# A change to a kernel

A Trainium2 kernel in raw Bass. Each change is traced through the code before it is run; then its result is given, and at the end why.

## The inputs

From the reference program:

~~~python
kernel_name = 'mk_flamingo_gated_d1_seqx_r4_fb8cf6'
~~~

The reference program's inputs, by name, type and shape:

~~~text
x: float32 [16, 256, 512]
ctx_2048: float32 [16, 256, 512]
g_xattn: float32 [1]
g_ffn: float32 [1]
L0_xattn_ssm_kernel: float32 [32, 512]
L0_xattn_D: float32 [32]
L0_ffn_conv_w: float32 [512, 2]
L0_ffn_Wq: float32 [512, 256]
L0_ffn_Wk: float32 [512, 256]
L0_ffn_Wv: float32 [512, 512]
L0_ffn_Wg: float32 [512, 512]
L0_ffn_router_w: float32 [16, 32, 2]
L0_ffn_Wout: float32 [512, 512]
~~~

## The kernel

This version passes the check below. Parts that the changes do not touch are left out, as marked.

~~~python
from contextlib import ExitStack
import numpy as np
import concourse.bass as bass
from concourse import mybir
ALU = mybir.AluOpType
ACT = mybir.ActivationFunctionType
F32 = mybir.dt.float32
F32R = mybir.dt.float32r
AX_X = mybir.AxisListType.X
P = 128
EPS = 1e-5
C_ID, C_MASK, C_RANK, C_COS, C_SIN, C_COLS = 0, 128, 256, 384, 400, 416
def view(ap, dims):
    return bass.AP(tensor=ap.tensor, offset=ap.offset, ap=[ap.ap[0]] + dims)
def can_wait(value):
    return not isinstance(value, int) or value > 0
def flamingo_gated_layer(nc, x, ctx_t, g_xattn, g_ffn, ssm_kernel, ssm_D, conv_w, Wq, Wk, Wv, Wg,
                         router_w, Wout, consts, out):
    NB, ROWS, L = x.shape
    HD = NB // 2
    NH = ROWS // HD
    CH = L // P
    RH, HDV, RATIO = router_w.shape
    DK = Wq.shape[1]
    HDK = DK // RH
    DV = Wv.shape[1]
    NROT = HD // 2
    PAIRS = RH // 2
    FULL = NROT * HD * NB
    HALF = HD // 2 * NB
    EXT = (HD + NROT) * NB
    ROW = HD * NB
    K0, LOG0 = DK, 2 * DK
    V0 = LOG0 + RH
    G0 = V0 + DV
    PROJ = G0 + DV
    xg = x.rearrange("b (h j) l -> h j b l", j=HD)
    og = out.rearrange("b (h j) l -> h j b l", j=HD)
    taps_dram = nc.dram_tensor("taps_dram", (NH, 2, P + L), F32, kind="Internal")
    with ExitStack() as stack:
        def sb(name, *free):
            return stack.enter_context(nc.sbuf_tensor(name, [P, *free], F32))
        def parts(name, *free):
            return [stack.enter_context(nc.sbuf_tensor(f"{name}_{k}", [P, *free], F32R)) for k in ("high", "low")]
        def setup_sb(name, *free):
            return setup.enter_context(nc.sbuf_tensor(name, [P, *free], F32))
        def sem(name):
            return stack.enter_context(nc.semaphore(name))
        const = sb("const", C_COLS)
        w_all_p = parts("w_all", CH, PROJ)
# ... lines 51 to 68 left out
        kv_pair = stack.enter_context(nc.sbuf_tensor("kv_pair", [P, 2, 2, CH, FULL + HALF], F32R))
        kv_p = [kv_pair[:, k, :, :, :] for k in range(2)]
        y_last = sb("y_last", CH, HALF)
        toep = stack.enter_context(nc.sbuf_tensor("toep", [P, 2, 2, L], F32R))
        z_terms = sb("z_terms", CH, 8 * ROW)
        x2 = sb("x2", 4, L)
        stats2 = sb("stats2", 6)
# ... lines 76 to 78 left out
        nmu2 = sb("nmu2", 1)
        nmr2 = sb("nmr2", 1)
        z = sb("z", L)
        ad = sb("ad", RH)
        u = sb("u", RH)
        sel = sb("sel", 2, RH, RATIO)
        th = sb("th", RH)
        th1 = sb("th1", RH)
        rth1 = sb("rth1", RH)
        ratio = sb("ratio", RH)
        eps_w = sb("eps_w", RH)
        o_var = sb("o_var", RH)
        o_ve = sb("o_ve", RH)
        o_rstd = sb("o_rstd", RH)
        setup = ExitStack()
        w_all = setup_sb("w_all", CH, PROJ)
        w_out = setup_sb("w_out", CH, L)
        w_tmp = z_terms[:, :, 0:DV]
        router = setup_sb("router", RH * HDV, RATIO)
        router_d = setup_sb("router_d", RH * HDV)
        taps = setup_sb("taps", P + L)
        taps_p = setup.enter_context(nc.sbuf_tensor("taps_p", [P, 2, P + L], F32R))
        setup.close()
        y_raw = sb("y_raw", CH, P)
        qk_sb = sb("qk_sb", 2 * RH, HDK)
        rot_a = sb("rot_a", 2 * RH, HDK)
        rot_b = sb("rot_b", 2 * RH, HDK)
        v_sb = sb("v_sb", DV)
        gate_sb = sb("gate_sb", DV)
        qke = sb("qke", 2 * RH, RATIO * HDK)
        qeT = sb("qeT", CH, P)
        keT = sb("keT", CH, P)
        att = sb("att", CH, CH, P)
        o_sq = sb("o_sq", RH, HDV)
        oT = sb("oT", CH, P)
        gated = sb("gated", DV)
        out_sb = sb("out_sb", 2, L)
        yT_p = parts("yT", CH, P)
        gatedT_p = parts("gatedT", CH, P)
        bank = [stack.enter_context(nc.psum_tensor(f"bank{i}", [P, 512], F32)) for i in range(8)]
        ident = const[:, C_ID:C_ID + P]
        mask = const[:, C_MASK:C_MASK + P]
        rank = const[:, C_RANK:C_RANK + P]
        s_taps_in, s_taps_out, s_consts, s_gates, s_wv, s_weights, s_wout = (
            sem(n) for n in ("s_taps_in", "s_taps_out", "s_consts", "s_gates", "s_wv", "s_weights", "s_wout"))
        s_x = [sem(f"s_x{i}") for i in range(2)]
        s_kx = [sem(f"s_kx{i}") for i in range(2)]
        s_toep = [sem(f"s_toep{i}") for i in range(2)]
        s_stored = [sem(f"s_stored{i}") for i in range(2)]
        taps_zero, taps_high, taps_ready, gates_ready, wout_ready = (
            sem("taps_zero"), sem("taps_high"), sem("taps_ready"), sem("gates_ready"), sem("wout_ready"))
        w_step, w_centred, w_high, w_ready, half_ready = (
            sem("w_step"), sem("w_centred"), sem("w_high"), sem("w_ready"), sem("half_ready"))
        conv_last_ps, last_copied, last_added = sem("conv_last_ps"), sem("last_copied"), sem("last_added")
        gatedT_ps, zT_ps, out_ps, logit_ps, q_ps, v_ps, g_ps, cnt_ps = (
            sem(n) for n in ("gatedT_ps", "zT_ps", "out_ps", "logit_ps", "q_ps", "v_ps", "g_ps", "cnt_ps"))
        conv_ps = [sem(f"conv_ps{i}") for i in range(CH)]
        qeT_ps, keT_ps, qT_ps, xo_ps, oT_ps, o_ps = (
            sem(n) for n in ("qeT_ps", "keT_ps", "qT_ps", "xo_ps", "oT_ps", "o_ps"))
        attn_ps = [sem(f"attn_ps{i}") for i in range(CH)]
        gatedT_high, y_cur, y_ready, th_ready, qk_copied, v_copied, gate_ready = (
            sem(n) for n in ("gatedT_high", "y_cur", "y_ready", "th_ready", "qk_copied", "v_copied", "gate_ready"))
        qeT_sb, keT_sb, qx_ready, oT_sb, o_squared = (
            sem(n) for n in ("qeT_sb", "keT_sb", "qx_ready", "oT_sb", "o_squared"))
        y_high = sem("y_high")
        kv_high = [sem(f"kv_high{i}") for i in range(CH)]
        kv_made = [sem(f"kv_made{i}") for i in range(CH)]
        rot_prod, rot_ready, rstd1_ready, rstd2_ready, o_rstd_ready = (
            sem(n) for n in ("rot_prod", "rot_ready", "rstd1_ready", "rstd2_ready", "o_rstd_ready"))
        kv_ready = [sem(f"kv_ready{i}") for i in range(CH)]
        mul_done = [sem(f"mul_done{i}") for i in range(CH)]
        mask_done = [sem(f"mask_done{i}") for i in range(CH)]
        y_low, gatedT_ready = sem("y_low"), sem("gatedT_ready")
        sum_done = [sem(f"sum_done{i}") for i in range(CH)]
# ... lines 153 to 159 left out
        FIRST, LAST = -2, NH
        def run(eng, step):
            def peeled(h):
                step(h // 2, h % 2, h % 4, 0 <= h - 1, 0 <= h < NH, 0 <= h + 1 < NH, h + 2 < NH)
            for h in range(FIRST, LAST + 1):
                peeled(h)
        SCORE_BANKS = (2, 4, 5, 3)
        PASSES = ((0, 0), (0, 1), (1, 0))
        block = stack.enter_context(nc.Block())
        @block.sync
        def _(eng):
            eng.dma_start(taps[0:NH, P:P + L], ssm_kernel).then_inc(s_taps_in, 16)
            eng.dma_start(d_tap[0:NH, :], ssm_D.rearrange("(h a) -> h a", a=1)).then_inc(s_taps_in, 16)
            eng.dma_start(kx[:, 0, :, :], ctx_t[0]).then_inc(s_kx[0], 16)
# ... lines 174 to 176 left out
            eng.wait_ge(taps_ready, 2)
            eng.dma_start(taps_dram.ap(), taps_p[0:NH, :, :].bitcast(F32)).then_inc(s_taps_out, 16)
            eng.wait_ge(s_taps_out, 16)
            def toeplitz(p, h):
                src = taps_dram.ap()[h, 0, :]
                src = bass.AP(tensor=src.tensor, offset=src.offset + 1, ap=[[1, P], [P + L, 2], [1, L]])
                eng.dma_start(toep[:, p, :, :].bitcast(F32), src).then_inc(s_toep[p], 16)
            def step(t, p, q, tail, back, front, pre):
                h = 2 * t + p
                if pre:
                    if not (isinstance(h, int) and h < -1):
                        if can_wait(h + 1):
                            eng.wait_ge(x2_ready, h + 1)
# ... lines 190 to 195 left out
                    if can_wait(h + 2):
                        eng.wait_ge(kv_made[CH - 1], h + 2)
                    eng.dma_start(kx[:, 1 - p, :, :], ctx_t[h + 3]).then_inc(s_kx[1 - p], 16)
                if tail:
                    eng.wait_ge(out_ready, h)
                    eng.dma_start(og[h - 1], out_sb[:, 1 - p, :]).then_inc(s_stored[1 - p], 16)
            run(eng, step)
            for p in range(2):
                eng.wait_ge(s_stored[p], 16 * (NH // 2))
        @block.tensor
        def _(eng):
            def transpose4(dst, src, last):
                for c in range(CH):
                    ins = nc.tensor.transpose(dst[:, c * P:(c + 1) * P], src(c), ident)
                ins.then_inc(last, 1)
            def add_transposed(h1):
                for c in range(CH):
                    eng.wait_ge(sum_done[max(c, 1)], h1 + 1)
                    for i in range(NROT):
                        ins = nc.tensor.matmul(bank[2][:, c * P:(c + 1) * P], z_terms[:, c, i * ROW:(i + 1) * ROW], ident,
                                               is_transpose=True, start=(c == 0 and i == 0), stop=(i == NROT - 1),
                                               skip_group_check=True)
                ins.then_inc(xo_ps, 1)
            def conv(p, lc, h1):
                for mc in range(lc + 1):
                    if lc == mc:
                        eng.wait_ge(kv_ready[mc], h1 + 1)
                    for i, (a, b) in enumerate(PASSES):
                        ins = nc.tensor.matmul(bank[lc % 2][:, :], toep[:, 1 - p, a, (lc - mc) * P:(lc - mc + 1) * P],
                                               kv_p[b][:, 1 - p, mc, 0:FULL],
                                               start=(mc == 0 and i == 0), stop=(mc == lc and i == len(PASSES) - 1))
                        if mc == lc and i == len(PASSES) - 1:
                            ins.then_inc(conv_ps[lc], 1)
            def conv_last(p, h1):
                eng.wait_ge(kv_ready[CH - 1], h1 + 1)
                both = bank[2][:, :].rearrange("p (k n) -> p k n", k=2)
                for diag in range(CH):
                    taps_block = slice(diag * P, (diag + 1) * P)
                    nc.tensor.matmul(both[:, :, diag * HALF:CH * HALF], toep[:, 1 - p, 0, taps_block],
                                     kv_pair[:, :, 1 - p, 0:CH - diag, FULL:FULL + HALF],
                                     start=(diag == 0), stop=False, skip_group_check=True)
                    ins = nc.tensor.matmul(both[:, 0, diag * HALF:CH * HALF], toep[:, 1 - p, 1, taps_block],
                                           kv_pair[:, 0, 1 - p, 0:CH - diag, FULL:FULL + HALF],
                                           start=False, stop=(diag == CH - 1), skip_group_check=True)
                ins.then_inc(conv_last_ps, 1)
            def project(dst, src_p, w_p, c0, cols, done, low_ready, value, passes=range(len(PASSES))):
                for i in passes:
                    a, b = PASSES[i]
                    if a == 1:
                        eng.wait_ge(low_ready, value)
                    for c in range(CH):
                        ins = nc.tensor.matmul(dst[:, 0:cols], src_p[a][:, c, :], w_p[b][:, c, c0:c0 + cols],
                                               start=(i == 0 and c == 0), stop=(i == len(PASSES) - 1 and c == CH - 1))
                        if i == len(PASSES) - 1 and c == CH - 1:
                            ins.then_inc(done, 1)
            eng.wait_ge(s_consts, 16)
            def step(t, p, q, tail, back, front, pre):
                h = 2 * t + p
                def attention_output():
                    for r in range(CH):
                        eng.wait_ge(mask_done[r], h)
                    eng.wait_ge(v_copied, h)
                    for c in range(CH):
                        for r in range(CH):
                            i = CH * c + r
                            ins = nc.tensor.matmul(bank[4][r * HDV:(r + 1) * HDV, c * P:(c + 1) * P],
                                                   v_sb[:, i * HDV:(i + 1) * HDV], att[:, r, c, :], start=True, stop=True)
                    ins.then_inc(oT_ps, 1)
                def scores():
                    eng.wait_ge(qeT_sb, h + 1)
# ... lines 266 to 270 left out
                    for c in range(CH):
                        for r in range(CH):
# ... lines 273 to 275 left out
                            if c == CH - 1:
                                ins.then_inc(attn_ps[r], 1)
                if back:
                    eng.wait_ge(z_ready, h + 1)
# ... lines 280 to 282 left out
                if front:
                    eng.wait_ge(s_toep[1 - p], 16 * (t + p + 1))
                    if can_wait(h + 1):
                        eng.wait_ge(mul_done[2], h + 1)
                    conv(p, 0, h + 1)
                    if can_wait(h + 1):
                        eng.wait_ge(mul_done[3], h + 1)
                    conv(p, 1, h + 1)
                if tail:
                    attention_output()
                if front:
                    eng.wait_ge(mul_done[0], h + 2)
                    conv(p, 2, h + 1)
                if tail:
# ... lines 297 to 304 left out
                if back:
                    if isinstance(h, int) and h == 0:
                        eng.wait_ge(w_ready, CH)
                    eng.wait_ge(y_high, h + 1)
                    if can_wait(h):
                        eng.wait_ge(mask_done[3], h)
                    project(bank[3], yT_p, w_all_p, 0, DK, q_ps, y_low, h + 1, passes=(0, 1))
                    if can_wait(h - 1):
                        eng.wait_ge(out_ready, h - 1)
                    project(bank[6], yT_p, w_all_p, K0, DK + RH, logit_ps, y_low, h + 1, passes=(0, 1))
                    project(bank[3], yT_p, w_all_p, 0, DK, q_ps, y_low, h + 1, passes=(2,))
                    project(bank[6], yT_p, w_all_p, K0, DK + RH, logit_ps, y_low, h + 1, passes=(2,))
                if front:
                    eng.wait_ge(mul_done[1], h + 2)
                    conv(p, 3, h + 1)
                if back:
                    eng.wait_ge(u_ready, h + 1)
                    eng.wait_ge(qk_copied, h + 1)
                    nc.tensor.matmul(bank[6][:, 0:RH], rank, u[:, :], start=True, stop=True).then_inc(cnt_ps, 1)
                if pre:
                    eng.wait_ge(qn_ready, h + 3)
                    if front:
                        eng.wait_ge(mul_last, h + 2)
                    transpose4(bank[2], lambda c: qn[:, c * P:(c + 1) * P], qT_ps)
                if back:
                    if can_wait(h):
                        eng.wait_ge(o_normed, h)
                    project(bank[4], yT_p, w_all_p, V0, DV, v_ps, y_low, h + 1)
                if tail:
                    eng.wait_ge(gated_ready, h)
                    if back:
                        eng.wait_ge(y_conv, h + 1)
                    else:
                        eng.wait_ge(keT_sb, h)
                    transpose4(bank[7], lambda c: gated[:, c * P:(c + 1) * P], gatedT_ps)
                if front:
                    if pre:
                        eng.wait_ge(qx_ready, h + 3)
                    add_transposed(h + 1)
                if back:
                    if can_wait(h):
                        eng.wait_ge(mask_done[2], h)
                    project(bank[5], yT_p, w_all_p, G0, DV, g_ps, y_low, h + 1)
                    eng.wait_ge(qke_ready, h + 1)
                    transpose4(bank[3], lambda c: qke[:, 4 * c:4 * c + 4, :], qeT_ps)
                    if tail:
                        eng.wait_ge(gatedT_ready, h)
                    transpose4(bank[7], lambda c: qke[:, RH + 4 * c:RH + 4 * c + 4, :], keT_ps)
                if tail:
                    if isinstance(h, int) and h == 1:
                        eng.wait_ge(w_ready, CH + 1)
                    eng.wait_ge(gatedT_high, h)
                    if back:
                        eng.wait_ge(ratio_ready, h + 1)
                    else:
                        eng.wait_ge(out_ready, h - 1)
                    project(bank[6], gatedT_p, w_out_p, 0, L, out_ps, gatedT_ready, h)
                if back:
                    scores()
            run(eng, step)
        @block.scalar
        def _(eng):
# ... lines 367 to 374 left out
            def weights_high(c):
                if c == 0:
                    eng.wait_ge(s_weights, 48)
                    eng.wait_ge(w_centred, 1)
                eng.activation(w_all_p[0][:, c, :], w_all[:, c, :], ACT.Copy).then_inc(w_high, 1)
            def output_weights_high():
                eng.wait_ge(s_wout, 16)
                eng.wait_ge(gates_ready, 1)
                eng.activation(w_out[:, :, :], w_out[:, :, :], ACT.Copy, scale=gates[:, 1:2]).then_inc(wout_ready, 1)
                eng.wait_ge(wout_ready, 1)
                eng.activation(w_out_p[0][:, :, :], w_out[:, :, :], ACT.Copy).then_inc(w_high, 1)
            def extend(dst, src, done):
                psum = src[:, :].rearrange("p (c n) -> p c n", c=CH)
                eng.activation(dst[:, :, 0:ROW], psum, ACT.Copy)
                eng.activation(dst[:, :, ROW:EXT], psum[:, :, 0:EXT - ROW], ACT.Copy).then_inc(done, 1)
            eng.wait_ge(taps_zero, 2)
            eng.activation(taps_p[0:NH, 0, :], taps[0:NH, :], ACT.Copy).then_inc(taps_high, 1)
            def kv_round(p, c, h2):
                eng.wait_ge(kv_made[c], h2 + 1)
                if can_wait(h2 - 1):
                    eng.wait_ge(conv_ps[CH - 1], h2 - 1)
                    eng.wait_ge(conv_last_ps, h2 - 1)
                eng.activation(kv_p[0][:, p, c, :], kv[:, c % 2, :], ACT.Copy).then_inc(kv_high[c], 1)
            def step(t, p, q, tail, back, front, pre):
# ... lines 399 to 403 left out
                if back:
# ... lines 405 to 409 left out
                    for c in range(CH):
                        ins = eng.activation(y_raw[:, c, :], bank[7][:, c * P:(c + 1) * P], ACT.Copy,
                                             scale=w_conv[:, c, 1:2])
                    ins.then_inc(y_cur, 1)
                if pre:
                    kv_round(p, 0, h + 2)
# ... lines 416 to 429 left out
                if back:
                    eng.wait_ge(y_conv, h + 1)
                    if can_wait(h):
                        eng.wait_ge(g_ps, h)
                    eng.activation(yT_p[0][:, :, :], y_raw[:, :, :], ACT.Silu).then_inc(y_high, 1)
                    eng.wait_ge(y_high, h + 1)
                    eng.activation(y_raw[:, :, :], y_raw[:, :, :], ACT.Silu).then_inc(y_ready, 1)
                if tail:
                    eng.wait_ge(o_ps, h)
# ... lines 439 to 457 left out
                if back:
# ... lines 459 to 472 left out
                    eng.activation(th1[:, :], th[:, :], ACT.Copy, bias=1.0).then_inc(th1_ready, 1)
                if pre:
                    eng.wait_ge(rstd1_ready, h + 3)
                    eng.activation(nmr1[:, :], nmu1[:, :], ACT.Copy, scale=rstd1[:, 0:1]).then_inc(nmr1_ready, 1)
# ... lines 477 to 482 left out
                    if can_wait(h + 1):
                        eng.wait_ge(mul_last, h + 1)
                        eng.wait_ge(mul_done[CH - 1], h + 1)
                    extend(qx[:, p, :, :], bank[2], qx_ready)
                if back:
                    eng.wait_ge(v_ps, h + 1)
                    if can_wait(h):
                        eng.wait_ge(oT_ps, h)
                    eng.activation(v_sb[:, :], bank[4][:, :], ACT.Copy).then_inc(v_copied, 1)
                if tail:
                    eng.wait_ge(gatedT_ps, h)
                    if can_wait(h - 1):
                        eng.wait_ge(out_ps, h - 1)
                    eng.activation(gatedT_p[0][:, :, :], bank[7][:, :].rearrange("p (c n) -> p c n", c=CH), ACT.Copy
                                   ).then_inc(gatedT_high, 1)
                if pre:
                    kv_round(p, 2, h + 2)
                    kv_round(p, 3, h + 2)
                if back:
                    eng.wait_ge(g_ps, h + 1)
                    if can_wait(h):
                        eng.wait_ge(gated_ready, h)
                    eng.activation(gate_sb[:, :], bank[5][:, :], ACT.Silu).then_inc(gate_ready, 1)
                if back:
                    eng.wait_ge(qeT_ps, h + 1)
                    if can_wait(h):
                        for r in range(CH):
                            eng.wait_ge(attn_ps[r], h)
                    eng.activation(qeT[:, :, :], bank[3][:, :].rearrange("p (c n) -> p c n", c=CH), ACT.Copy
                                   ).then_inc(qeT_sb, 1)
                    eng.wait_ge(keT_ps, h + 1)
                    eng.activation(keT[:, :, :], bank[7][:, :].rearrange("p (c n) -> p c n", c=CH), ACT.Copy
                                   ).then_inc(keT_sb, 1)
                if front:
                    eng.wait_ge(rstd2_ready, h + 2)
                    eng.activation(nmr2[:, :], nmu2[:, :], ACT.Copy, scale=rstd2[:, 0:1]).then_inc(nmr2_ready, 1)
                    if can_wait(h + 1):
                        eng.wait_ge(zT_ps, h + 1)
                    eng.wait_ge(nmr2_ready, h + 2)
                    eng.activation(z[:, :], x2[:, (q + 1) % 4, :], ACT.Identity, scale=rstd2[:, 0:1], bias=nmr2[:, 0:1]
                                   ).then_inc(z_ready, 1)
            run(eng, step)
        @block.gpsimd
        def _(eng):
            eng.memset(minus_half[:, :], -0.5).then_inc(half_ready, 1)
            eng.wait_ge(half_ready, 1)
            eng.wait_ge(s_consts, 16)
            def products(t, p, c, h2):
                if c == 0:
                    eng.wait_ge(s_kx[p], 16 * (t + 2))
                if c >= 2:
                    eng.wait_ge(kv_ready[c - 2], h2 + 1)
                elif can_wait(h2):
                    eng.wait_ge(kv_ready[c + 2], h2)
                eng.tensor_tensor(view(kv[:, c % 2, 0:FULL], [[ROW, NROT], [1, ROW]]),
                                  view(kx[:, p, c, 0:ROW], [[0, NROT], [1, ROW]]),
                                  view(kx[:, p, c, 0:ROW], [[NB, NROT], [1, ROW]]), ALU.mult)
                eng.tensor_tensor(kv[:, c % 2, FULL:FULL + HALF], kx[:, p, c, 0:HALF],
                                  kx[:, p, c, HALF:2 * HALF], ALU.mult).then_inc(kv_made[c], 1)
            def kv_rest(p, c, h2):
                eng.wait_ge(kv_high[c], h2 + 1)
                eng.tensor_tensor(kv_p[1][:, p, c, :], kv[:, c % 2, :], kv_p[0][:, p, c, :].bitcast(F32), ALU.subtract
                                  ).then_inc(kv_ready[c], 1)
            def rsqrt(dst, src, n, ready, value, done):
                eng.wait_ge(ready, value)
                eng.tensor_tensor(dst[:, 0:n], src[:, 0:n], minus_half[:, 0:n], ALU.pow).then_inc(done, 1)
            def step(t, p, q, tail, back, front, pre):
                h = 2 * t + p
                if pre:
# ... lines 552 to 559 left out
                if back:
# ... lines 561 to 566 left out
                    for a in range(2):
                        s = const[:, C_SIN + a * hf:C_SIN + a * hf + 1]
                        eng.tensor_tensor(rot_b[:, :, a * hf:(a + 1) * hf], qk_sb[:, :, (1 - a) * hf:(2 - a) * hf],
                                          view(s, [[0, 2 * RH], [1, hf]]), ALU.mult).then_inc(rot_prod, 1)
                    eng.wait_ge(rot_prod, 3 * h + 3)
                    eng.tensor_tensor(rot_a[:, :, :], rot_a[:, :, :], rot_b[:, :, :], ALU.add).then_inc(rot_ready, 1)
                if pre:
                    products(t, p, 2, h + 2)
# ... lines 575 to 582 left out
        def _(eng):
            eng.memset(taps[0:NH, 0:P], 0.0).then_inc(taps_zero, 1)
            eng.wait_ge(s_taps_in, 32)
            eng.tensor_tensor(taps[0:NH, P:P + 1], taps[0:NH, P:P + 1], d_tap[0:NH, :], ALU.add).then_inc(taps_zero, 1)
            eng.memset(u[:, :], 0.0).then_inc(taps_ready, 1)
            eng.wait_ge(taps_high, 1)
            eng.tensor_tensor(taps_p[0:NH, 1, :], taps[0:NH, :], taps_p[0:NH, 0, :].bitcast(F32), ALU.subtract
                              ).then_inc(taps_ready, 1)
            def prepare_weights():
                wv = w_all[:, :, V0:V0 + DV]
                eng.wait_ge(s_wv, 32)
                eng.tensor_tensor(router_d[:, :], router[:, :, 1], router[:, :, 0], ALU.subtract).then_inc(w_step, 1)
                eng.wait_ge(w_step, 1)
                eng.tensor_tensor(w_tmp, wv, view(router_d[:, 0:1], [[0, CH], [1, DV]]), ALU.mult
                                  ).then_inc(w_step, 1)
                eng.wait_ge(w_step, 2)
                for c in range(CH):
                    eng.tensor_reduce(w_all[:, c, LOG0:LOG0 + RH],
                                  w_tmp[:, c, :].rearrange("p (h v) -> p h v", v=HDV), AX_X, ALU.add
                                      ).then_inc(w_step, 1)
                for c in range(CH):
                    eng.tensor_reduce(w_mean[:, c, :], wv[:, c, :].rearrange("p (h v) -> p h v", v=HDV), AX_X, ALU.add
                                      ).then_inc(w_step, 1)
                eng.wait_ge(w_step, 2 + 2 * CH)
                eng.tensor_scalar(w_mean[:, :, :], w_mean[:, :, :], 1.0 / HDV, None, ALU.mult).then_inc(w_step, 1)
                eng.wait_ge(w_step, 3 + 2 * CH)
                for c in range(CH):
                    per_head = wv[:, c, :].rearrange("p (h v) -> p h v", v=HDV)
                    ins = eng.tensor_tensor(per_head, per_head, view(w_mean[:, c, 0:1], [[1, RH], [0, HDV]]), ALU.subtract)
                ins.then_inc(w_centred, 1)
            def weights_low(c):
                eng.wait_ge(w_high, c + 1)
                eng.tensor_tensor(w_all_p[1][:, c, :], w_all[:, c, :], w_all_p[0][:, c, :].bitcast(F32), ALU.subtract
                                  ).then_inc(w_ready, 1)
            def output_weights_low():
                eng.wait_ge(w_high, CH + 1)
                eng.tensor_tensor(w_out_p[1][:, :, :], w_out[:, :, :], w_out_p[0][:, :, :].bitcast(F32), ALU.subtract
                                  ).then_inc(w_ready, 1)
            def multiply(p, lc, h1):
                eng.wait_ge(conv_ps[lc], h1 + 1)
                if lc == 0:
                    eng.wait_ge(qx_ready, h1 + 1)
                    if can_wait(h1):
                        eng.wait_ge(xo_ps, h1)
                q = qx[:, 1 - p, lc, 0:1]
                y = bank[lc % 2]
                eng.tensor_tensor(view(z_terms[:, lc, 0:1], [[ROW, NROT], [1, ROW]]),
                                  view(y[:, 0:1], [[ROW, NROT], [1, ROW]]),
                                  view(q, [[NB, NROT], [1, ROW]]), ALU.mult)
                first = 4 * ROW + NB
                eng.tensor_tensor(view(z_terms[:, lc, first:first + 1], [[ROW + NB, NROT - 1], [1, ROW]]),
                                  view(y[:, ROW:ROW + 1], [[ROW, NROT - 1], [1, ROW]]),
                                  view(q, [[0, NROT - 1], [1, ROW]]), ALU.mult).then_inc(mul_done[lc], 1)
            def add_halves(chunks, h1):
                eng.wait_ge(mul_last, h1 + 1)
                eng.wait_ge(mul_done[chunks.stop - 1], h1 + 1)
                half = NROT * ROW
                eng.tensor_tensor(z_terms[:, chunks, 0:half], z_terms[:, chunks, 0:half], z_terms[:, chunks, half:2 * half],
                                  ALU.add).then_inc(sum_done[chunks.stop - 1], 1)
            def mask_scores(r):
                eng.tensor_tensor(att[:, r, :, :], bank[SCORE_BANKS[r]][:, :].rearrange("p (c n) -> p c n", c=CH),
                                  view(mask[:, 0:1], [[0, CH], [1, P]]), ALU.mult).then_inc(mask_done[r], 1)
            def expand():
                eng.tensor_tensor(view(qke[:, 0, 0:1], [[RATIO * HDK, 2 * RH], [HDK, RATIO], [1, HDK]]),
                                  view(rot_a[:, 0, 0:1], [[HDK, 2 * RH], [0, RATIO], [1, HDK]]),
                                  view(sel[:, 0, 0, 0:1], [[RATIO, 2 * RH], [1, RATIO], [0, HDK]]),
                                  ALU.mult).then_inc(qke_ready, 1)
            def multiply_last(p, h1):
                eng.wait_ge(conv_last_ps, h1 + 1)
                both = bank[2][:, :].rearrange("p (k c n) -> p k c n", k=2, c=CH)
                eng.wait_ge(last_copied, h1 + 1)
                eng.tensor_tensor(y_last[:, :, :], both[:, 0, :, :], y_last[:, :, :], ALU.add).then_inc(last_added, 1)
                eng.wait_ge(last_added, h1 + 1)
                y = view(y_last[:, 0, 0:1], [[HALF, CH], [NB, 4], [1, NB]])
                q = qx[:, 1 - p, 0, :]
                a, b = 4 * ROW, 7 * ROW + HALF
                eng.tensor_tensor(view(z_terms[:, 0, a:a + 1], [[8 * ROW, CH], [ROW + NB, 4], [1, NB]]), y,
                                  view(q[:, HALF:HALF + 1], [[EXT, CH], [NB, 4], [1, NB]]), ALU.mult)
                eng.tensor_tensor(view(z_terms[:, 0, b:b + 1], [[8 * ROW, CH], [NB, 4], [1, NB]]), y,
                                  view(q[:, 0:1], [[EXT, CH], [NB, 4], [1, NB]]), ALU.mult).then_inc(mul_last, 1)
            def step(t, p, q, tail, back, front, pre):
                h = 2 * t + p
                setup_step = isinstance(h, int) and h == -1
                if front:
                    multiply(p, 0, h + 1)
                if back:
                    eng.wait_ge(y_cur, h + 1)
                    for c in range(CH):
                        cur = y_raw[:, c, :].rearrange("p (j l) -> p j l", l=NB)[:, :, 1:NB]
                        prev = bank[7][:, c * P:(c + 1) * P].rearrange("p (j l) -> p j l", l=NB)[:, :, 0:NB - 1]
                        ins = eng.scalar_tensor_tensor(out=cur, in0=prev, scalar=w_conv[:, c, 0:1], in1=cur,
                                                       op0=ALU.mult, op1=ALU.add)
                    ins.then_inc(y_conv, 1)
                if front:
                    multiply(p, 1, h + 1)
# ... lines 678 to 684 left out
                if tail:
                    eng.wait_ge(o_squared, h)
                    eng.tensor_reduce(o_var[:, :], o_sq[:, :, :], AX_X, ALU.add).then_inc(o_summed, 1)
                    eng.wait_ge(o_summed, h)
                    eng.wait_ge(eps_ready, h)
                    eng.scalar_tensor_tensor(out=o_ve[:, :], in0=o_var[:, :], scalar=1.0 / HDV, in1=eps_w[:, :],
                                             op0=ALU.mult, op1=ALU.add).then_inc(o_ve_ready, 1)
                if pre:
                    eng.wait_ge(s_x[p], 16 * (t + 2))
                    eng.bn_stats(stats1[:, :], x_in[:, p, :]).then_inc(bn1_done, 1)
# ... lines 695 to 700 left out
                    eng.tensor_scalar(nmu1[:, :], mv1[:, 0:1], -1.0, None, ALU.mult)
                    eng.tensor_scalar(ve1[:, :], mv1[:, 1:2], EPS, None, ALU.add).then_inc(ve1_ready, 1)
                if front:
                    multiply(p, 2, h + 1)
                if front:
                    multiply_last(p, h + 1)
                if back:
                    eng.wait_ge(ad_ready, h + 1)
                    if can_wait(h):
                        eng.wait_ge(cnt_ps, h)
                        eng.wait_ge(qke_ready, h)
                    d = view(bank[6][:, DK:DK + 1], [[0, 2], [1, RH]])
                    eng.tensor_scalar(sel[:, :, :, 0], d, 0.0, None, ALU.is_le)
                    eng.tensor_scalar(sel[:, :, :, 1], d, 0.0, None, ALU.is_gt)
                    eng.tensor_scalar(u[:, :], bank[6][:, DK:DK + RH], 0.0, 0.5, ALU.is_gt, ALU.subtract).then_inc(u_ready, 1)
                if setup_step:
                    weights_low(2)
                if isinstance(h, int) and h == 0:
                    output_weights_low()
                if isinstance(h, int) and h == -2:
                    prepare_weights()
                    weights_low(0)
                if front:
                    add_halves(slice(0, 2), h + 1)
                if tail:
                    eng.wait_ge(o_rstd_ready, h)
                    if can_wait(h - 1):
                        eng.wait_ge(gatedT_ps, h - 1)
                    eng.tensor_tensor(gated[:, :].rearrange("p (a n) -> p a n", n=HDV),
                                      bank[4][:, :].rearrange("p (a n) -> p a n", n=HDV),
                                      view(o_rstd[:, 0:1], [[1, RH], [0, HDV]]), ALU.mult).then_inc(o_normed, 1)
                    eng.wait_ge(o_normed, h)
                    eng.wait_ge(gate_ready, h)
                    eng.tensor_tensor(gated[:, :], gated[:, :], gate_sb[:, :], ALU.mult).then_inc(gated_ready, 1)
                if back:
                    eng.wait_ge(th1_ready, h + 1)
                    eng.reciprocal(rth1[:, :], th1[:, :]).then_inc(rth1_ready, 1)
                if front:
                    multiply(p, 3, h + 1)
                    add_halves(slice(2, 3), h + 1)
                    add_halves(slice(3, 4), h + 1)
                if back:
                    eng.wait_ge(cnt_ps, h + 1)
                    eng.wait_ge(rth1_ready, h + 1)
                    eng.tensor_tensor(ratio[:, :], rth1[:, :], bank[6][:, 0:RH], ALU.mult).then_inc(ratio_ready, 1)
                if tail:
                    eng.wait_ge(gatedT_high, h)
                    eng.tensor_tensor(gatedT_p[1][:, :, :], bank[7][:, :].rearrange("p (c n) -> p c n", c=CH),
                                      gatedT_p[0][:, :, :].bitcast(F32), ALU.subtract).then_inc(gatedT_ready, 1)
                if back:
                    eng.wait_ge(rot_ready, h + 1)
                    if can_wait(h):
                        eng.wait_ge(keT_ps, h)
                        eng.wait_ge(qeT_ps, h)
                    expand()
                if front:
                    eng.wait_ge(xo_ps, h + 2)
                    if isinstance(h, int) and h == -1:
                        eng.wait_ge(gates_ready, 1)
                    eng.scalar_tensor_tensor(out=x2[:, (q + 1) % 4, :], in0=bank[2][:, :], scalar=gates[:, 0:1],
                                             in1=x_in[:, 1 - p, :], op0=ALU.mult, op1=ALU.add).then_inc(x2_ready, 1)
                    eng.wait_ge(x2_ready, h + 2)
                    eng.bn_stats(stats2[:, :], x2[:, (q + 1) % 4, :]).then_inc(bn2_done, 1)
                    eng.wait_ge(bn2_done, h + 2)
                    eng.memset(held[:, :], 0.0)
                    eng.bn_aggr(mv2[:, :], stats2[:, :]).then_inc(mv2_done, 1)
                    eng.wait_ge(mv2_done, h + 2)
                    if can_wait(h + 1):
                        eng.wait_ge(z_ready, h + 1)
                    eng.tensor_scalar(nmu2[:, :], mv2[:, 0:1], -1.0, None, ALU.mult)
                    eng.tensor_scalar(ve2[:, :], mv2[:, 1:2], EPS, None, ALU.add).then_inc(ve2_ready, 1)
                if back:
                    eng.wait_ge(ratio_ready, h + 1)
                    eng.scalar_tensor_tensor(out=eps_w[:, :], in0=ratio[:, :], scalar=4 * EPS, in1=ratio[:, :],
                                             op0=ALU.mult, op1=ALU.mult).then_inc(eps_ready, 1)
                if setup_step:
                    weights_low(3)
                if isinstance(h, int) and h == 0:
                    eng.wait_ge(w_ready, CH + 1)
                if tail:
                    eng.wait_ge(out_ps, h)
                    if not isinstance(h, int) or h >= 3:
                        eng.wait_ge(s_stored[1 - p], 16 * (t + p - 1))
                    eng.tensor_tensor(out_sb[:, 1 - p, :], bank[6][:, :], x2[:, (q - 1) % 4, :], ALU.add
                                      ).then_inc(out_ready, 1)
                if back:
                    for r in range(CH):
                        eng.wait_ge(attn_ps[r], h + 1)
                        if r == 0 and can_wait(h):
                            eng.wait_ge(oT_ps, h)
                        mask_scores(r)
            run(eng, step)
def shape_constants(NB, HDK):
    p = np.arange(P)
    pos = p % NB
    same = (p[:, None] // NB == p[None, :] // NB) & (pos[:, None] <= pos[None, :])
    inv = (np.float32(1.0) / np.float32(10000.0) ** (np.arange(0, HDK, 2, dtype=np.float32) / np.float32(HDK)))
    f = pos[:, None].astype(np.float32) * inv[None, :].astype(np.float32)
    cos, sin = np.cos(f), np.sin(f)
    rank = same + np.diag(pos + 1.0)
    parts = [np.eye(P), same * HDK ** -0.5, rank, cos, cos, -sin, sin]
    return np.concatenate([a.astype(np.float32) for a in parts], axis=1)
_NAMES = ["x", "ctx_2048", "g_xattn", "g_ffn", "L0_xattn_ssm_kernel", "L0_xattn_D", "L0_ffn_conv_w", "L0_ffn_Wq",
          "L0_ffn_Wk", "L0_ffn_Wv", "L0_ffn_Wg", "L0_ffn_router_w", "L0_ffn_Wout"]
def context_columns(ctx, HD, NH):
    NB, ROWS, L = ctx.shape
    a = ctx.reshape(NB, NH, HD, L // P, P)[..., ::-1].transpose(1, 4, 3, 2, 0)
    a = np.concatenate([a, a[:, :, :, :HD // 2]], axis=3)
    return np.ascontiguousarray(a.reshape(NH, P, L // P, (HD + HD // 2) * NB))
def kernel(**inputs):
# ... lines 811 to 814 left out
    for name in _NAMES:
# ... lines 816 to 820 left out
        args.append(nc.dram_tensor(f"in_{name}", a.shape, mybir.dt.from_np(a.dtype), kind="ExternalInput").ap())
    c = shape_constants(inputs["x"].shape[0], inputs["L0_ffn_Wq"].shape[1] // inputs["L0_ffn_router_w"].shape[0])
    arrays["shape_consts"] = c
    args.append(nc.dram_tensor("shape_consts", c.shape, F32, kind="ExternalInput").ap())
    args.append(nc.dram_tensor("out_x", inputs["x"].shape, F32, kind="ExternalOutput").ap())
# ... lines 826 to 829 left out
~~~

## The check

Each version is built for the chip and then run in the instruction-level simulator with its race detector on. The run must end, and the outputs must be finite and agree with the reference within bounds. A version can fail by a data race, a semaphore race, a deadlock, NaN or inf, wrong values, a read of memory that it has not written, or a refusal by the build. The simulator fills memory that was never written with NaN and refuses most reads of bytes that still belong to an earlier tile. The race detector takes semaphore waits and drains, with what follows from them, as order. Queue order serves between TensorE's matmuls and transposes, except in the row-tile case below; on another engine it does not order a compute instruction's write after an earlier compute instruction's read, whatever the distance. It also counts as data races, when nothing orders them, two engines on one PSUM bank and 32-partition quadrant, reads included; two matmuls from different row tiles of one tiling mode into one bank and quadrant; and two Pool instructions in which different Q7 cores both read or both write the same 16 partitions, the cores being counted from each operand's start partition. A wait on an engine's compute instruction covers its earlier compute instructions. Most reads of SBUF or PSUM bytes last written under another tensor's name are refused, padding included.

## Change 1, to the kernel above

~~~diff
--- before.py
+++ after.py
@@ -91,15 +91,17 @@
         o_ve = sb("o_ve", RH)
         o_rstd = sb("o_rstd", RH)
         setup = ExitStack()
+        taps = setup_sb("taps", P + L)
+        taps_p = setup.enter_context(nc.sbuf_tensor("taps_p", [P, 2, P + L], F32R))
         w_all = setup_sb("w_all", CH, PROJ)
         w_out = setup_sb("w_out", CH, L)
         w_tmp = z_terms[:, :, 0:DV]
         router = setup_sb("router", RH * HDV, RATIO)
         router_d = setup_sb("router_d", RH * HDV)
-        taps = setup_sb("taps", P + L)
-        taps_p = setup.enter_context(nc.sbuf_tensor("taps_p", [P, 2, P + L], F32R))
         setup.close()
         y_raw = sb("y_raw", CH, P)
+        z_sum = y_raw
+        yT_p = parts("yT", CH, P)
         qk_sb = sb("qk_sb", 2 * RH, HDK)
         rot_a = sb("rot_a", 2 * RH, HDK)
         rot_b = sb("rot_b", 2 * RH, HDK)
@@ -113,7 +115,6 @@
         oT = sb("oT", CH, P)
         gated = sb("gated", DV)
         out_sb = sb("out_sb", 2, L)
-        yT_p = parts("yT", CH, P)
         gatedT_p = parts("gatedT", CH, P)
         bank = [stack.enter_context(nc.psum_tensor(f"bank{i}", [P, 512], F32)) for i in range(8)]
         ident = const[:, C_ID:C_ID + P]
@@ -208,13 +209,10 @@
                 for c in range(CH):
                     ins = nc.tensor.transpose(dst[:, c * P:(c + 1) * P], src(c), ident)
                 ins.then_inc(last, 1)
-            def add_transposed(h1):
+            def transpose_sums(h1):
                 for c in range(CH):
-                    eng.wait_ge(sum_done[max(c, 1)], h1 + 1)
-                    for i in range(NROT):
-                        ins = nc.tensor.matmul(bank[2][:, c * P:(c + 1) * P], z_terms[:, c, i * ROW:(i + 1) * ROW], ident,
-                                               is_transpose=True, start=(c == 0 and i == 0), stop=(i == NROT - 1),
-                                               skip_group_check=True)
+                    eng.wait_ge(sum_done[c], h1 + 1)
+                    ins = nc.tensor.transpose(bank[2][:, c * P:(c + 1) * P], z_sum[:, c, :], ident)
                 ins.then_inc(xo_ps, 1)
             def conv(p, lc, h1):
                 for mc in range(lc + 1):
@@ -337,14 +335,15 @@
                     else:
                         eng.wait_ge(keT_sb, h)
                     transpose4(bank[7], lambda c: gated[:, c * P:(c + 1) * P], gatedT_ps)
+                if back:
+                    if can_wait(h):
+                        eng.wait_ge(mask_done[2], h)
+                    project(bank[5], yT_p, w_all_p, G0, DV, g_ps, y_low, h + 1)
                 if front:
                     if pre:
                         eng.wait_ge(qx_ready, h + 3)
-                    add_transposed(h + 1)
-                if back:
-                    if can_wait(h):
-                        eng.wait_ge(mask_done[2], h)
-                    project(bank[5], yT_p, w_all_p, G0, DV, g_ps, y_low, h + 1)
+                    transpose_sums(h + 1)
+                if back:
                     eng.wait_ge(qke_ready, h + 1)
                     transpose4(bank[3], lambda c: qke[:, 4 * c:4 * c + 4, :], qeT_ps)
                     if tail:
@@ -495,14 +494,13 @@
                         eng.wait_ge(out_ps, h - 1)
                     eng.activation(gatedT_p[0][:, :, :], bank[7][:, :].rearrange("p (c n) -> p c n", c=CH), ACT.Copy
                                    ).then_inc(gatedT_high, 1)
-                if pre:
-                    kv_round(p, 2, h + 2)
-                    kv_round(p, 3, h + 2)
                 if back:
                     eng.wait_ge(g_ps, h + 1)
                     if can_wait(h):
                         eng.wait_ge(gated_ready, h)
                     eng.activation(gate_sb[:, :], bank[5][:, :], ACT.Silu).then_inc(gate_ready, 1)
+                if pre:
+                    kv_round(p, 2, h + 2)
                 if back:
                     eng.wait_ge(qeT_ps, h + 1)
                     if can_wait(h):
@@ -513,6 +511,8 @@
                     eng.wait_ge(keT_ps, h + 1)
                     eng.activation(keT[:, :, :], bank[7][:, :].rearrange("p (c n) -> p c n", c=CH), ACT.Copy
                                    ).then_inc(keT_sb, 1)
+                if pre:
+                    kv_round(p, 3, h + 2)
                 if front:
                     eng.wait_ge(rstd2_ready, h + 2)
                     eng.activation(nmr2[:, :], nmu2[:, :], ACT.Copy, scale=rstd2[:, 0:1]).then_inc(nmr2_ready, 1)
@@ -623,7 +623,7 @@
                 if lc == 0:
                     eng.wait_ge(qx_ready, h1 + 1)
                     if can_wait(h1):
-                        eng.wait_ge(xo_ps, h1)
+                        eng.wait_ge(sum_done[CH - 1], h1)
                 q = qx[:, 1 - p, lc, 0:1]
                 y = bank[lc % 2]
                 eng.tensor_tensor(view(z_terms[:, lc, 0:1], [[ROW, NROT], [1, ROW]]),
@@ -633,12 +633,13 @@
                 eng.tensor_tensor(view(z_terms[:, lc, first:first + 1], [[ROW + NB, NROT - 1], [1, ROW]]),
                                   view(y[:, ROW:ROW + 1], [[ROW, NROT - 1], [1, ROW]]),
                                   view(q, [[0, NROT - 1], [1, ROW]]), ALU.mult).then_inc(mul_done[lc], 1)
-            def add_halves(chunks, h1):
+            def sum_terms(c, h1):
                 eng.wait_ge(mul_last, h1 + 1)
-                eng.wait_ge(mul_done[chunks.stop - 1], h1 + 1)
-                half = NROT * ROW
-                eng.tensor_tensor(z_terms[:, chunks, 0:half], z_terms[:, chunks, 0:half], z_terms[:, chunks, half:2 * half],
-                                  ALU.add).then_inc(sum_done[chunks.stop - 1], 1)
+                eng.wait_ge(mul_done[c], h1 + 1)
+                if can_wait(h1):
+                    eng.wait_ge(xo_ps, h1)
+                eng.tensor_reduce(z_sum[:, c, :], view(z_terms[:, c, 0:1], [[1, ROW], [ROW, 2 * NROT]]), AX_X, ALU.add
+                                  ).then_inc(sum_done[c], 1)
             def mask_scores(r):
                 eng.tensor_tensor(att[:, r, :, :], bank[SCORE_BANKS[r]][:, :].rearrange("p (c n) -> p c n", c=CH),
                                   view(mask[:, 0:1], [[0, CH], [1, P]]), ALU.mult).then_inc(mask_done[r], 1)
@@ -721,7 +722,8 @@
                     prepare_weights()
                     weights_low(0)
                 if front:
-                    add_halves(slice(0, 2), h + 1)
+                    sum_terms(0, h + 1)
+                    sum_terms(1, h + 1)
                 if tail:
                     eng.wait_ge(o_rstd_ready, h)
                     if can_wait(h - 1):
@@ -737,8 +739,14 @@
                     eng.reciprocal(rth1[:, :], th1[:, :]).then_inc(rth1_ready, 1)
                 if front:
                     multiply(p, 3, h + 1)
-                    add_halves(slice(2, 3), h + 1)
-                    add_halves(slice(3, 4), h + 1)
+                    sum_terms(2, h + 1)
+                    sum_terms(3, h + 1)
+                if back:
+                    eng.wait_ge(rot_ready, h + 1)
+                    if can_wait(h):
+                        eng.wait_ge(keT_ps, h)
+                        eng.wait_ge(qeT_ps, h)
+                    expand()
                 if back:
                     eng.wait_ge(cnt_ps, h + 1)
                     eng.wait_ge(rth1_ready, h + 1)
@@ -747,12 +755,6 @@
                     eng.wait_ge(gatedT_high, h)
                     eng.tensor_tensor(gatedT_p[1][:, :, :], bank[7][:, :].rearrange("p (c n) -> p c n", c=CH),
                                       gatedT_p[0][:, :, :].bitcast(F32), ALU.subtract).then_inc(gatedT_ready, 1)
-                if back:
-                    eng.wait_ge(rot_ready, h + 1)
-                    if can_wait(h):
-                        eng.wait_ge(keT_ps, h)
-                        eng.wait_ge(qeT_ps, h)
-                    expand()
                 if front:
                     eng.wait_ge(xo_ps, h + 2)
                     if isinstance(h, int) and h == -1:
~~~

### Trace

1. The diff, hunk by hunk.
 - Allocation: `taps` and `taps_p` move to the front of the overlaid setup region. `yT_p` is allocated right after `y_raw`, and `z_sum = y_raw`.
 - TensorE: `add_transposed` becomes `transpose_sums`, four transposes of `z_sum` into bank 2, waiting on `sum_done[c]`. The V-gate projection (bank 5, `g_ps`) moves ahead of it.
 - ScalarE: `kv_round` 2 moves after the gate, and `kv_round` 3 after `keT`.
 - VectorE: `multiply` waits on `sum_done[3]` instead of `xo_ps`. `add_halves` becomes `sum_terms(c)`, a reduce into `z_sum`. `expand()` moves before `ratio` and the low part of `gatedT`.

2. Shapes. The 512-column banks and `[[ROW, NROT]...]` fit ROW=128, NROT=4, HD=8, NB=16, HALF=64 and CH=4. `z_sum[:, c, :]` is 128 wide, equal to ROW. The input view `[[1,128],[128,8]]` reduces the innermost axis of eight terms. The output is SBUF fp32 and the instruction is on VectorE, which is legal.

3. Are all 1024 columns of a chunk written? The first multiply covers 0-511. The second, from 528 with step 144, covers 528-655, 672-799 and 816-943. `multiply_last` covers 512-527, 656-671, 800-815, 944-959 and, from 7*128+64=960, up to 1023. The cover is complete. The sum of eight terms equals the old halves plus four accumulated transposes, so the values agree within fp32 rounding.

4. Overlay bytes per partition. New setup: `taps` 0-2560, `taps_p` 2560-7680, `w_all` (4*1552*4=24832) to 32512, `w_out` to 40704, `router` to 44800, `router_d` to 46848. New users: `y_raw` 0-2048, `yT` to 6144, `qk_sb` to 8192, then `rot_a`, `rot_b`, `v_sb`, `gate_sb` to 16384, `qke` to 20480, `qeT`, `keT` to 24576, `att` to 32768, `o_sq`, `oT`, `gated` to 38912, `out_sb` to 43008, `gatedT` to 47104. The end is unchanged.

5. Does the first `z_sum` write, at h=-1, hit live setup data? It touches only `taps`. ScalarE's read is covered by `wait_ge(taps_high, 1)`. VectorE's own read comes before `mul_last`, and `sum_terms` waits `mul_last >= 1`. `w_all`, still needed by `weights_low(3)` in that step, starts at 7680. Closed.

6. `yT_p` and `qk_sb` cover `taps_p`, which a DMA reads. That DMA finishes before `wait_ge(s_taps_out, 16)`, then come the Toeplitz loads, `s_toep`, conv, and finally z and bank 7 at h=0. `qk_sb` and later tensors over `w_all` follow projections behind `wait_ge(w_ready, CH)`. `att` touches 256 bytes of `w_out`; its write follows VectorE's `wait_ge(w_ready, CH + 1)` at h=0. `o_sq`, `oT`, `gated`, `out_sb` and `gatedT` are tail work at h=1 or later, behind `mask_done`. Closed.

7. Can `sum_terms(0, h+1)` overwrite `y_raw` while step h still uses it? Step h uses it in `y_cur`, `y_conv`, two Silu activations and the low part. The `y_low` instruction is in left-out lines. Before the sums, VectorE waits `ad_ready >= h+1` and reads the logits in bank 6. Pass 2 of the logit projection waits `y_low >= h+1`. If the low subtraction is on VectorE itself, `mul_last >= h+2` also covers it. At h=-1 there is no `back`; at h=NH-1 there is no `front`. The printed chain closes it, apart from the unseen writer of `ad`.

8. The other way round: ScalarE writes `y_raw` at step h+1 from bank 7. That bank holds the transposes of z, issued behind `z_ready >= h+2`. z follows `rstd2`, `ve2_ready`, `x2_ready` and VectorE's `wait_ge(xo_ps, h + 2)`. So the TensorE reads of `z_sum` are finished. Closed.

9. `z_terms` reuse: `multiply(.., 0, h1)` waits `sum_done[3] >= h1`. At h1=1 that is the fourth reduce of round 0, which covers the three before it. TensorE no longer reads `z_terms`. The reduce of chunk c waits `mul_last` and `mul_done[c]`, both at h1+1. The next round's write to `z_sum` waits `xo_ps >= h1`. Closed.

10. Bank 2: `transpose_sums` waits `sum_done[0]`, reached after `mul_last >= h1+1`, so VectorE's read is over. ScalarE's `extend` read is behind `qx_ready >= h+3` when `pre` holds; at h=NH-2 no new `qn` is transposed. Four transposes to disjoint columns need no accumulation.

11. `expand()` reads `sel`, written earlier on the same VectorE, and the Trainium skill's VectorE page says the pipeline drain alone does not make such a read safe. Formerly `cnt_ps >= h+1` came before it. Which wait covers it now? With `front`, `sum_terms(3)` waits `mul_done[3]`, incremented after the `sel` writes. At h=NH-1, without `front`, `tail` is true and `wait_ge(o_normed, h)` waits on a VectorE instruction later than `sel`. At h=0 `front` is true. `rot_a` is behind `rot_ready`; the reuse of `qke` keeps both transposes' waits. Closed on every trip.

12. Deadlock: ScalarE now needs `g_ps >= h+1` before `kv_round` 2. TensorE needs only `mask_done[2] >= h` beyond what `gatedT_ps` already required, and `gated_ready` was already behind that. `kv_round` 3 now needs `qeT_ps` and `keT_ps`. These need `sum_done[3]`, `qx_ready`, `rot_ready` and `gatedT_ready`. `conv(p, 3, h+1)` uses `kv_ready[3] >= h+2`, made one step before. `rot_ready` is issued on Pool before `products(t, p, 2, ...)`. `gatedT_ready` needs `cnt_ps` and `gatedT_high`, both earlier. `rstd2` is consumed after `kv_round` 3. Pool's left-out lines around `kv_rest` are not shown, but no printed need forms a cycle.

13. Bank 5: the projection keeps `mask_done[2]`, and the gate read keeps `g_ps`. `qeT_sb` still follows the gate on ScalarE, so the score matmuls keep that order. `yT_p[0]` reuse still waits `g_ps >= h`, its last reader.

14. No fault is found. The riskiest new access is the reduce into `y_raw`, closed before by `ad_ready` through `y_low`, and after by `xo_ps` through `z_ready` and the bank 7 transposes. The remaining doubt lies in left-out Pool and ScalarE lines. The forecast is a pass.

Verdict before the run: it passes the check (chance of passing: 87 in 100).

### Result

The version passed the check. It also gave the right result on a Trainium2 chip.

## Why change 1 passed

A near version failed with a data race:

~~~text
RaceCondition: Single-core race (core 0)
WRITE(yT_high) without proper synchronization with prior op WRITE(w_out) that updates s_wout to 16, but this WRITE only waited on s_wout >= 0. The prior op is SDMA packets on HWDGE queue of Activation (qActDynamicHW) engines 0,1,2,3,4,5,6,7,8,9,10,11,12,13,14,15 (#8 on engine 0).
Prior Instruction I-7006 : ACT DMACopy out=[dt.float32@w_out_set:[[2048, 128], [512, 4], [1, 512]]] in=[dt.float32@in_L0_ffn_Wout_set:[[512, 128], [65536, 4], [1, 512]]] queue=qActDynamicHW mode=Copy oob_is_err=True cce_op=AluOpType.bypass single_packet=False ant_dge_precooked=True  update:S[s_wout]+=16
[cut]
~~~

From that version to this one:

~~~diff
--- before.py
+++ after.py
@@ -102,4 +102,5 @@
         y_raw = sb("y_raw", CH, P)
         z_sum = y_raw
+        yT_p = parts("yT", CH, P)
         qk_sb = sb("qk_sb", 2 * RH, HDK)
         rot_a = sb("rot_a", 2 * RH, HDK)
@@ -115,5 +116,4 @@
         gated = sb("gated", DV)
         out_sb = sb("out_sb", 2, L)
-        yT_p = parts("yT", CH, P)
         gatedT_p = parts("gatedT", CH, P)
         bank = [stack.enter_context(nc.psum_tensor(f"bank{i}", [P, 512], F32)) for i in range(8)]
~~~

The kernel overlays `y_raw`, `yT_p` and later tensors on setup buffers released by `setup.close()`. Its weakest spot is where `yT_p` lands.

Here `yT_p = parts("yT", CH, P)` follows `y_raw`, so relative to the region's start `yT_high` takes bytes 2048-4096, over `taps` (0-2560) and `taps_p` (2560-7680). Both were finished with early: ScalarE's read signals `taps_high`, VectorE's signals `taps_ready`, and the load back into `toep` follows `wait_ge(s_taps_out, 16)`.

In the near version `yT_p` follows `out_sb`. Assuming the same setup order, `yT_high` takes 38912-40960 and shares 1792 bytes with `w_out` (32512-40704). The message names this pair: WRITE(yT_high) against the DMA that writes `w_out`, with `s_wout` waited only to 0. At h=0 the Silu into `yT_p[0]` has no printed wait on `s_wout`, so a late load could overwrite yT, or yT could spoil the weights.

In the kernel before the change `w_out` ended at 33024, below `yT_high`, so address kept them apart.

The deciding rule, from the message: a write over bytes that a DMA fills must be ordered after that DMA's completion, here `s_wout` at 16. The DMA page agrees that only the full 16 means the data landed. The chip gave the right result for this version; the near version on a chip: not run.

The trace in hindsight. The forecast was right. Step 4 decided it: its byte table recounts exactly and puts `yT` far below `w_out` at 32512. Step 6 closed `taps_p` under it, naming only `taps_p` although the last 512 bytes of `taps` lie under `yT_high` too; the same chain covers them. Step 14 ranked the reduce into `y_raw` as riskiest, while the near run shows the placement of `yT_p` was a live hazard. Step 7 rested on the unseen writer of `ad` and the unseen `y_low` instruction, step 8 on the left-out bank 7 transposes, and step 12 on left-out Pool lines. The pass settles these doubts for the checker; the chip run showed a right result only.

To carry over. When tensors are reordered in a region that overlays setup buffers, add up both layouts in bytes and, for each overlap with a DMA destination, find the wait on that DMA's full count before the first new write.
